# A change to a kernel

A Trainium2 kernel in raw Bass. Each change is traced through the code before it is run; then its result is given, and at the end why.

## The inputs

From the reference program:

~~~python
kernel_name = 'mk_dlrm_tower_d1_rec_4e8d9b'
~~~

The reference program's inputs, by name, type and shape:

~~~text
r_x: float32 [1024, 2048]
ids: int32 [1024, 4]
tbl_0: float32 [10000, 4]
tbl_1: float32 [1000000, 4]
tbl_2: float32 [1000, 4]
tbl_3: float32 [1000000, 4]
W_top1: float32 [2560, 512]
b_top1: float32 [512]
W_top2: float32 [512, 256]
b_top2: float32 [256]
W_top3: float32 [256, 1]
L0_rec_er_W1: float32 [2048, 2048]
L0_rec_er_b1: float32 [2048]
L0_rec_er_g1: float32 [2048]
L0_rec_er_be1: float32 [2048]
L0_rec_er_W2: float32 [2048, 2048]
L0_rec_er_b2: float32 [2048]
L0_rec_ei_W1: float32 [2048, 2048]
L0_rec_ei_b1: float32 [2048]
L0_rec_ei_g1: float32 [2048]
L0_rec_ei_be1: float32 [2048]
L0_rec_ei_W2: float32 [2048, 2048]
L0_rec_ei_b2: float32 [2048]
L0_rec_Wq_r: float32 [512, 512]
L0_rec_bq_r: float32 [512]
L0_rec_Wq_i: float32 [512, 512]
L0_rec_bq_i: float32 [512]
L0_rec_Wk_r: float32 [512, 512]
L0_rec_bk_r: float32 [512]
L0_rec_Wk_i: float32 [512, 512]
L0_rec_bk_i: float32 [512]
L0_rec_Wv_r: float32 [512, 512]
L0_rec_bv_r: float32 [512]
L0_rec_Wv_i: float32 [512, 512]
L0_rec_bv_i: float32 [512]
L0_rec_Wo_r: float32 [512, 512]
L0_rec_bo_r: float32 [512]
L0_rec_Wo_i: float32 [512, 512]
L0_rec_bo_i: float32 [512]
L0_rec_int_Wr: float32 [4, 512, 512]
L0_rec_int_Wi: float32 [4, 512, 512]
L0_rec_meas_Mr: float32 [512, 512]
L0_rec_meas_Mi: float32 [512, 512]
L0_rec_post_W: float32 [512, 512]
L0_rec_post_b: float32 [512]
L0_rec_post_g: float32 [512]
L0_rec_post_be: float32 [512]
~~~

## The kernel

This version passes the check below. Parts that the changes do not touch are left out, as marked.

~~~python
from contextlib import ExitStack
import concourse.bass as bass
from concourse import mybir
F32 = mybir.dt.float32
F32R = mybir.dt.float32r
I32 = mybir.dt.int32
U32 = mybir.dt.uint32
ALU = mybir.AluOpType
ACT = mybir.ActivationFunctionType
AX_X = mybir.AxisListType.X
P = 128
BATCH, IN, HID, D, N, OUT, TOP = 1024, 2048, 2048, 512, 4, 512, 512
HEADS, HD = 8, 64
HALF = 512
HALVES = BATCH // HALF
BT = HALF // P
KX = IN // P
KH = HID // P
KD = D // P
STEPS = 2 * HALVES
RING = 4
G = 4
LN_EPS = 1e-5
EPS = 1e-8
TINY = 2.0 ** -84
SCALE = HD ** -0.5
RAW_STEP = KX + 4 * KH + N * KH + 3 * KD
USE_STEP = 4 * KH + N * KH + 3 * KD
SET0_STEP = 2 + 2 + 6
SET1_STEP = 2 + 4 + 2 + 6
STREAMS = N * 4 * KD
RAW_MIX = STREAMS + 2 * KX
RAW_MIX0 = STEPS * RAW_STEP
USE_MIX0 = STEPS * USE_STEP
TAIL0 = HALVES * RAW_MIX
# ... lines 36 to 42 left out
SET0_ALL, SET1_ALL = HALVES * SET0_MIX + 36, HALVES * SET1_MIX + 28
UNITS = 2 * BT
BLOCK = P // N
BLOCKS = HALF // BLOCK
ZBUF = 5
AHEAD_DENSE = 6
TAIL_QUADS = 7
ENC_COLS = 3 * KH
MIX_COLS = 2 * KD + 2 * KD + 4 + 2 + 2
class Count:
    def __init__(self, sem, start=0):
        self.sem, self.start, self.n = sem, start, 0
# ... lines 55 to 62 left out
def build(nc, enc_w, xs, enc_rows, enc_cols, wo, int_w, post_w, top1, top2, mix_cols, post_row,
          ids, tables, y):
    ctx = ExitStack()
    with ctx:
        def sem(name):
            return ctx.enter_context(nc.semaphore(name))
        address = [(nc.sbuf_base + 31) // 32 * 32]
        def place(name, shape, dtype, offset=None):
            size = 4
            for d in shape[1:]:
                size *= d
            if offset is None:
                offset = address[0]
                address[0] += (size + 31) // 32 * 32
            return nc.alloc_sbuf_tensor_at(name, shape, dtype, offset=offset)
# ... lines 78 to 84 left out
        KB = 1024
        at_in = [place(f"at_in{c}", [P, BT, D], F32, a0 + (24 + 32 * c) * KB) for c in range(2)]
        rstage = place("rstage", [P, 2, BT, D], F32, s0)
        top_part = [place(f"top_part{i}", [P, 4, HALF], F32, s0 + (16 - 8 * i) * KB) for i in range(HALVES)]
# ... lines 89 to 91 left out
        sup = place("sup", [P, BT, 2, D], F32, s0 + 24 * KB)
# ... lines 93 to 95 left out
        hid2 = [place(f"hid2_{h}", [P, 2, HALF], F32, s0 + 4 * h * KB) for h in range(HALVES)]
# ... lines 97 to 100 left out
        aa = place("aa", [P, 2, D], F32, s0 + 60 * KB)
        stage2 = place("stage2", [P, BT, D], F32, s0 + 40 * KB)
        q0 = address[0]
# ... lines 104 to 110 left out
        cc = place("cc", [P, 6, 256], F32, q0 + 16 * KB)
        ww = place("ww", [P, N, 256], F32, q0 + 22 * KB)
        c2 = place("c2", [P, 2, 256], F32, q0 + 26 * KB)
        pre_raw = place("pre_raw", [P, 2, 512], F32, q0)
        pre_hi = place("pre_hi", [P, 2, 512], F32R, q0 + 4 * KB)
# ... lines 116 to 122 stand in the diff
        nsum = place("nsum", [P, HALF], F32, q0 + 26 * KB)
        y_sb = place("y_sb", [1, BATCH], F32, s0 + 16 * KB)
# ... lines 125 to 133 left out
        tail_z = [stage, stage2]
        junk = stage[:, 0, :]
        cols = place("cols", [P, ENC_COLS], F32)
        mcols = place("mcols", [P, MIX_COLS], F32)
        prow = rows[:, 0:OUT]
        pm = rows[:, OUT:HID].rearrange("p (a d) -> p a d", d=256)
        ident = place("ident", [P, P], F32)
# ... lines 141 to 147 stand in the diff
        ids_sb = place("ids_sb", [P, 8 * N], I32)
# ... lines 149 to 155 stand in the diff
        enc_lo = nc.dram_tensor("enc_lo_scratch", [2, USE_STEP, P, 512], F32).ap()
        turned_strength = nc.dram_tensor("strength_scratch", [BT, P, N, N], F32).ap()
        late_lo = nc.dram_tensor("late_lo_scratch", [EARLY, P, 512], F32).ap()
        att = nc.dram_tensor("att_scratch", [HALVES, 2, N, BT, P, D], F32).ap()
# ... lines 160 to 167 left out
        chunk_used = sem("chunk_used")
        block_done = sem("block_done")
        turned = sem("turned")
        bank_free = [sem("banks0_free"), sem("banks1_free")]
        h_done = sem("h_done")
        rows_loaded, cols_loaded = sem("rows_loaded"), sem("cols_loaded")
        consts = sem("consts")
# ... lines 175 to 198 left out
        sup_step = sem("sup_step")
# ... lines 200 to 202 left out
        sup_sq, sup_sum, sup_root = sem("sup_sq"), sem("sup_sum"), sem("sup_root")
# ... lines 204 to 206 left out
        folds = sem("folds")
        z_loaded = [sem(f"z_loaded{i}") for i in range(ZBUF)]
        z_squared, z_summed, z_seeded, z_rooted = sem("z_squared"), sem("z_summed"), sem("z_seeded"), sem("z_rooted")
        blocks_built, zeros_found = sem("blocks_built"), sem("zeros_found")
        u_done, v_done, p_done, g_done, q_done = sem("u_done"), sem("v_done"), sem("p_done"), sem("g_done"), sem("q_done")
# ... lines 212 to 217 stand in the diff
        WO_AT, INT_AT, TOP1_AT = 0, 2 * KD, 2 * KD + 8 * N
        POST_AT, TOP2_AT = TOP1_AT + KD + KX, TOP1_AT + KD + KX + 3 * KD
# ... lines 220 to 233 left out
        def _(sp):
# ... lines 235 to 389 left out
            def tail_quad(q):
                for j in range(RING):
                    src, width = ((post_w[q % 2, j], 512) if q < 4 else (post_w[2, j], 512) if q == 4 else
                                  (top1[j], 512) if q == 5 else (top2[j], 256))
                    reload(RAW_MIX0 + TAIL0 + 4 * q + j, j, src, LOWS_E1 + RING + HALVES * KX, width)
# ... lines 395 to 491 left out
            sp.wait_ge(sup_step, 12 + 6 * UNITS)
# ... lines 493 to 497 left out
            at = 2
            for g in range(ZBUF, BLOCKS):
                to = min((AHEAD_DENSE + g) // 2, KX // 2)
                dense_quads(1, at, max(at, to))
                at = max(at, to)
                block_load(g)
            for q in range(TAIL_QUADS):
                tail_quad(q)
        @block.gpsimd
        def _(pool):
            pool.memset(ident[:, :], 0.0).then_inc(consts, 1)
            pool.memset(epsc[:, 0:1], LN_EPS).then_inc(consts, 1)
# ... lines 510 to 516 stand in the diff
                pool.wait_ge(hi_done, chunk + 1)
                if stored is not None:
                    pool.wait_ge(lo_stored[stored[0]], 16 * stored[1] + 16)
                pool.tensor_tensor(lo, raw[:, j, 0:width], hi.bitcast(F32), ALU.subtract)\
# ... lines 521 to 532 left out
            def early_low(i):
# ... lines 534 to 536 left out
                width = early_item(i)[1]
# ... lines 538 to 626 left out
            def stream(n, last):
                square_sum(n * 2 + 1, 1)
                finish(n * 2, n, 0)
                if not last:
                    square_sum(n * 2 + 2, 0)
                finish(n * 2 + 1, n, 1, last)
# ... lines 633 to 635 left out
            dense = RAW_MIX0 + RAW_MIX + STREAMS
            def block_sum(g):
                pool.wait_ge(z_squared, g + 1)
                if g >= 2:
                    pool.wait_ge(u_done, g - 1)
# ... lines 641 to 654 stand in the diff
                pool.tensor_tensor(nsq[:, 0:4, :], nsq[:, 0:4, :], nsq[:, 4:8, :], ALU.add).then_inc(norm_step, 1)
                pool.wait_ge(norm_step, 3 * j + 1)
                pool.tensor_tensor(nsq[:, 0:2, :], nsq[:, 0:2, :], nsq[:, 2:4, :], ALU.add).then_inc(norm_step, 1)
# ... lines 658 to 664 stand in the diff
                low(dense + 2 * k + 1, j, w_hi[:, j, :], w_lo[:, j, :])
            for k in range(4):
                dense_low(k)
            block_sum(0)
# ... lines 669 to 681 stand in the diff
            for j in range((BLOCKS - 5) // 2 + 1, BLOCKS // 2):
                norm_sums(j)
        @block.scalar
        def _(act):
# ... lines 686 to 704 left out
            def high_part(dst, s, b, bias):
                if bias is None:
                    ins = act.activation(dst, bank(s, b), ACT.Copy)
# ... lines 708 to 726 left out
            def early_high(i):
# ... lines 728 to 730 left out
                width = early_item(i)[1]
                act.activation(pre_hi[:, i % 2, 0:width], pre_raw[:, i % 2, 0:width], ACT.Identity)\
                    .then_inc(pre_hi_done, 1)
            def encoder_step(t, tiles=None, last_step=False):
# ... lines 735 to 753 left out
                else:
# ... lines 755 to 761 stand in the diff
                prepare(ACT.Gelu, t * 2 + 1)
                act.dma_start(rows[:, 0:3 * D], enc_rows[t % 2, :, HID:HID + 3 * D].broadcast_to([P, 3 * D]))\
# ... lines 764 to 766 left out
                for k in range(KH):
                    act.wait_ge(turned, t * KH + (k + 1))
                    act.wait_ge(tmp_done, t * KH + (k + 1))
                    act.activation(gf[:, k % 2, :], bank(1, k % 4), ACT.Gelu,
                                   scale=cols[:, k:k + 1], bias=cols[:, KH + k:KH + k + 1])
                    act.activation(a_hi[:, k, :], bank(1, k % 4), ACT.Gelu,
                                   scale=cols[:, k:k + 1], bias=cols[:, KH + k:KH + k + 1])\
# ... lines 774 to 778 left out
                for n in range(N):
                    q0 = c1 + (n + 1) * KH, u1 + (n + 1) * KH
# ... lines 781 to 832 left out
            def stream(half, n, tile=None, units=False, last=False):
                cn = n * 16 + (RAW_MIX0 + half * RAW_MIX)
                un = n * 16 + (USE_MIX0 + half * RAW_MIX)
                def stream_highs(q):
                    for j in range(RING):
                        at = WO_AT + 4 * q + j if q < 2 else n * 8 + (INT_AT + 4 * (q - 2) + j)
                        high(cn + (4 * q + j), un + (4 * q + j), j, w_hi[:, j, :], lo=(late_lo[at], j))
                stream_highs(0)
                for c in range(2):
                    for k in range(KD):
                        act.wait_ge(turned, n * 8 + (f0 + half * (8 * N) + 4 * c + k + 1))
                        high_part(a_hi[:, 8 * c + k, :], 1 - c, k, None)
                if not last:
                    at_load(half, n + 1)
                if units:
                    magnitudes(n * 2 + 1, 1)
                for c in range(2):
                    stream_highs(c + 1)
                    act.wait_ge(chunk_used, un + (4 * c + 8))
                    for k in range(KD):
                        high_part(a_hi[:, 4 + 4 * c + k, :], 1 - c, k, mcols[:, KD * c + k:KD * c + k + 1])
                act.wait_ge(block_done, n * 2 + (half * (2 * N) + 9 * STEPS + 1))
                act.wait_ge(ri_stored[0], n * 16 + (half * (16 * N) + 16))
                for b in range(BT):
                    act.activation(rstage[:, 0, b, :], bank(1, b), ACT.Copy).then_inc(bank_free[1], 1)
                stream_highs(3)
                if tile is not None:
                    softmax(tile)
                if units and not last:
                    magnitudes(n * 2 + 2, 0)
                act.wait_ge(chunk_used, un + 20)
                act.wait_ge(ri_stored[1], n * 16 + (half * (16 * N) + 16))
                for b in range(BT):
                    act.activation(rstage[:, 1, b, :], bank(0, b), ACT.Copy).then_inc(bank_free[0], 1)
# ... lines 867 to 892 left out
            for i in range(N):
                act.dma_start(sT[i * BLOCK:(i + 1) * BLOCK, :, :].rearrange("b (t q) j -> b t q j", q=N),
                              turned_strength[:, :, i, :].rearrange("t (q b) j -> b t q j", b=BLOCK))\
                    .then_inc(strength_loaded, 16)
            act.wait_ge(ao_stored, (BT * G + 3 * (BT - 1)) * 32 + 32)
            for i, count in enumerate((BT - 1 + G // 2, G // 2)):
# ... lines 899 to 917 stand in the diff
                for c in range(2):
# ... lines 919 to 931 stand in the diff
                    lo = None if j % 2 else (late_lo[TOP1_AT + KD + k], j)
                    at = q0 + 2 * k + j % 2
                    high(RAW_MIX0 + at, USE_MIX0 + at, j, w_hi[:, j, :], lo=lo)
            def block_squares(g):
                act.wait_ge(z_loaded[g % ZBUF], 64 * (g // ZBUF) + 64)
                if g >= 2:
                    act.wait_ge(z_summed, g - 1)
                act.activation(zsq[:, g % 2], zt[:, g % ZBUF], ACT.Square).then_inc(z_squared, 1)
            def block_roots(g):
# ... lines 941 to 950 stand in the diff
                act.activation(a_hi[:, 8:16, 2 * BLOCK * j:2 * BLOCK * (j + 1)], turned_sup, ACT.Copy).then_inc(st_high, 1)
                if j:
                    act.wait_ge(norm_step, 3 * j)
                act.activation(nsq[:, :, :], turned_sup, ACT.Square).then_inc(norm_in, 1)
# ... lines 955 to 991 stand in the diff
                    act.wait_ge(tmp_done, STEPS * KH + 4 * h + (k + 1))
                    act.activation(gf[:, k % 2, :], tail_z[h][:, k, :], ACT.Sqrt)
                    act.activation(a_hi[:, 8 * h + k, :], tail_z[h][:, k, :], ACT.Sqrt).then_inc(h_done, 1)
            def deviation(h):
                act.wait_ge(var_done, (STEPS + 1 + h) * BT)
                act.activation(ln[:, 0, :], mv[:, :, 1], ACT.Sqrt, bias=epsc[:, 0:1]).then_inc(sd_done, 1)
            def post_gelu(h):
                for k in range(KD):
# ... lines 1000 to 1016 stand in the diff
            act.activation(nrm[:, 2:4, :], nrm[:, 2:4, :], ACT.Sqrt, bias=epsc[:, 1:2]).then_inc(sup_root, 1)
# ... lines 1018 to 1020 left out
            prepare(ACT.Gelu, 2 * STEPS)
            tail_highs(5)
# ... lines 1023 to 1032 stand in the diff
        @block.tensor
        def _(pe):
            pe.sem_inc(chunk_used, RING)
            for s in range(2):
                pe.sem_inc(bank_free[s], 4)
# ... lines 1038 to 1041 left out
            def act_stationary(s, hi, lo, j, start, stop):
# ... lines 1043 to 1046 left out
            def weight_stationary(s, hi, lo, j, start, stop, tiles=4):
# ... lines 1048 to 1051 left out
            def banks(s, value, n=4):
                pe.wait_ge(bank_free[s], value + (n - 1))
            def turn(s, b, srcs):
                for i, src in enumerate(srcs):
                    last = pe.transpose(bank(s, b)[:, i * P:(i + 1) * P], src, ident[:, :])
                last.then_inc(turned, 1)
            def encoder_step(t, again):
                c0, f0, f1 = t * RAW_STEP, t * (4 * SET0_STEP) + 1, t * (4 * SET1_STEP) + 1
                def split(chunk, use, j):
# ... lines 1061 to 1072 left out
                for m in range(1, 4):
                    s = m % 2
                    banks(s, (f0, f1)[s] + 4 * (m // 2))
                    for k in range(KX):
                        split(c0 + (2 * KX + KH * (m - 1) + k), KX * m + k, k % RING)
                        act_stationary(s, a_hi[:, k, :], a_lo[:, k, :], k % RING, k == 0, k == KX - 1)\
                            .then_inc(chunk_used, 1)
                c1 = c0 + (2 * KX + 3 * KH)
                def turn_hidden(k):
# ... lines 1082 to 1088 stand in the diff
                    s = n % 2
                    banks(s, (f0 + 8, f1 + 24)[s] + 4 * (n // 2))
                    for k in range(KH):
# ... lines 1092 to 1094 left out
                        weight_stationary(s, a_hi[:, k, :], a_lo[:, k, :], k % RING, k == 0, k == KH - 1)\
                            .then_inc(chunk_used, 1)
# ... lines 1097 to 1099 left out
                for w in range(3):
                    for n in range(N):
                        s = n % 2
                        banks(s, (f0 + 16, f1 + 32)[s] + (8 * w + 4 * (n // 2)))
                        for k in range(KD):
# ... lines 1105 to 1108 left out
                            if n == N - 1:
                                last.then_inc(chunk_used, 1)
                        if n < N - 1:
                            last.then_inc(block_done, 1)
            with pe.Fori(0, 2) as t:
                encoder_step(t, False)
            with pe.Fori(2, STEPS) as t:
                encoder_step(t, True)
            f0 = 4 * STEPS * SET0_STEP + 1
# ... lines 1118 to 1125 stand in the diff
                        pe.wait_ge(hi_done, chunk[0] + (k + 1))
                        pe.wait_ge(lo_loaded[k], chunk[1] + 16 * lo_round(chunk[2], k))
                    args = (s, a_hi[:, base + k, :], a_lo[:, base + k, :], k, start and k == 0, stop and k == KD - 1)
                    last = way(*args, tiles) if way is weight_stationary else way(*args)
                    if release:
                        last.then_inc(chunk_used, 1)
                if done is not None:
                    last.then_inc(done, 1)
# ... lines 1134 to 1161 left out
            def dense(half):
                banks(1, f1 + half * (SET1_MIX + 4) + 16 * N)
                for k in range(KX):
                    dense_step(half, k)
            def turn_sup(e0, e1):
                pe.wait_ge(sup_step, 12 + 6 * UNITS)
                for c in range(2):
                    banks(c, (e0, e1)[c])
                    for k in range(KD):
                        turn(c, k, [sup[:, b, c, k * P:(k + 1) * P] for b in range(BT)])
            def block_sums(g):
                pe.wait_ge(blocks_built, g + 1)
                pe.wait_ge(u_done, g + 1)
# ... lines 1175 to 1181 stand in the diff
                pe.wait_ge(zeros_found, g + 1)
                if g:
# ... lines 1184 to 1190 stand in the diff
                    pe.wait_ge(st_free, g // 2)
                    pe.wait_ge(norm_in, g // 2)
# ... lines 1193 to 1217 stand in the diff
                pe.wait_ge(st_free, BLOCKS // 2)
# ... lines 1219 to 1258 stand in the diff
            dense(0)
            streams(1)
            e0, e1 = f0 + HALVES * SET0_MIX, f1 + 2 * 16 * N + 4
            turn_sup(e0, e1)
            cosines(e0, e1)
# ... lines 1264 to 1274 stand in the diff
            step = Count(dve_step)
            def link(ins):
                ins.then_inc(dve_step, 1)
                dve.wait_ge(dve_step, step.next())
            def low_part(lo, hi, s, b, bias):
                if bias is None:
                    ins = dve.tensor_tensor(lo, bank(s, b), hi.bitcast(F32), ALU.subtract)
                else:
                    ins = dve.scalar_tensor_tensor(out=lo, in0=bank(s, b), scalar=bias, in1=hi.bitcast(F32),
# ... lines 1284 to 1445 left out
            def stream(half, n, pieces):
                hn = n * 16 + (h0 + half * (16 * N))
                for c in range(2):
                    for k in range(KD):
                        dve.wait_ge(h_done, hn + (4 * c + k + 1))
                        low_part(a_lo[:, 8 * c + k, :], a_hi[:, 8 * c + k, :], 1 - c, k, None)
                for c in range(2):
                    pieces[c]()
                    for k in range(KD):
                        dve.wait_ge(h_done, hn + (8 + 4 * c + k + 1))
                        low_part(a_lo[:, 4 + 4 * c + k, :], a_hi[:, 4 + 4 * c + k, :], 1 - c, k,
                                 mcols[:, KD * c + k:KD * c + k + 1])
                pieces[2]()
                dve.wait_ge(block_done, n * 2 + (9 * STEPS + half * (2 * N) + 2))
                for b in range(BT):
                    dve.tensor_tensor(rstage[:, 0, b, :], rstage[:, 0, b, :], bank(1, b), ALU.subtract)\
                        .then_inc(bank_free[1], 1)
            def dense(half):
                dve.wait_ge(chunk_used, USE_MIX0 + RING + (half + 1) * RAW_MIX)
                if half:
                    dve.wait_ge(ri_stored[1], 2 * 16 * N + 16)
                for k in range(4):
                    dve.tensor_scalar(top_part[half][:, k, :], bank(1, k),
                                      mcols[:, 4 * KD + k:4 * KD + k + 1], None, ALU.add).then_inc(bank_free[1], 1)
# ... lines 1470 to 1562 left out
            hs = h0 + HALVES * 16 * N
            m0 = 4 * STEPS * SET0_STEP + 4 + HALVES * SET0_MIX
            m1 = 4 * STEPS * SET1_STEP + HALVES * SET1_MIX
            d0 = 9 * STEPS + HALVES * 2 * N
            used = USE_MIX0 + RING + TAIL0
            def transposes():
                for c in range(2):
                    for k in range(KD):
                        dve.wait_ge(h_done, hs + (4 * c + k + 1))
                        low_part(a_lo[:, 4 * c + k, :], a_hi[:, 4 * c + k, :], c, k, None)
            def block_units(g):
                dve.wait_ge(z_rooted, g + 1)
                yg, tg = y0[:, g % 2, :], yz[:, g % 2, :]
                link(dve.tensor_tensor(tg, aa[:, g % 2, :], tg, ALU.mult))
                link(dve.scalar_tensor_tensor(out=yg, in0=tg, scalar=-3.0, in1=yg, op0=ALU.add, op1=ALU.mult))
                dve.tensor_tensor(uz[:, g % 2], zt[:, g % ZBUF], y0[:, g % 2:g % 2 + 1, :].broadcast_to([P, 2, D]),
                                  ALU.mult).then_inc(u_done, 1)
            def block_products(g):
                dve.wait_ge(v_done, g + 1)
                if g >= 2:
                    dve.wait_ge(g_done, g - 1)
                dve.tensor_tensor(pp[:, g % 2], ps[:, 0:2, :], uz[:, g % 2], ALU.mult).then_inc(p_done, 1)
# ... lines 1585 to 1596 left out
            block_units(0)
            dve.wait_ge(sup_sq, 2 * BT)
# ... lines 1599 to 1604 stand in the diff
                    block_products(i)
                if i + 1 < BLOCKS:
# ... lines 1607 to 1616 stand in the diff
                    dve.tensor_tensor(a_lo[:, dst + k, :], gf[:, k % 2, :], a_hi[:, dst + k, :].bitcast(F32),
# ... lines 1618 to 1624 stand in the diff
                    dve.wait_ge(bank_free[0], m0 + (8 + 8 * h + k + 1))
                    dve.tensor_tensor(z[:, k, :], z[:, k, :], z[:, k, :], ALU.mult).then_inc(dve_step, 1)
                    step.next()
                for k in range(4):
                    dve.wait_ge(dve_step, step.now - 3 + k)
                    dve.wait_ge(bank_free[1], m1 + (8 + 4 * h + k + 1))
                    dve.tensor_tensor(z[:, k, :], z[:, k, :], meas_q[:, k, :], ALU.add).then_inc(amp_in, 1)
                split(8 * h, h, 8 + 4 * h)
            def post(h):
                if h:
                    dve.wait_ge(chunk_used, used + 5 * KD)
# ... lines 1636 to 1645 stand in the diff
                norm_scales(1, h + (STEPS + 1))
                for b in range(BT):
                    z = tail_z[h][:, b, :]
# ... lines 1649 to 1655 stand in the diff
            def top(h):
                if h:
                    dve.wait_ge(chunk_used, used + 6 * KD)
# ... lines 1659 to 1677 stand in the diff
            link(dve.reciprocal(nrm[:, 0:2, :], nrm[:, 2:4, :]))
            measure(1)
# ... lines 1680 to 1736 left out
~~~

## The check

Each version is built for the chip and then run in the instruction-level simulator with its race detector on. The run must end, and the outputs must be finite and agree with the reference within bounds. A version can fail by a data race, a semaphore race, a deadlock, NaN or inf, wrong values, a read of memory that it has not written, or a refusal by the build. The simulator fills memory that was never written with NaN and refuses most reads of bytes that still belong to an earlier tile. The race detector takes semaphore waits and drains, with what follows from them, as order. Queue order serves between TensorE's matmuls and transposes, except in the row-tile case below; on another engine it does not order a compute instruction's write after an earlier compute instruction's read, whatever the distance. It also counts as data races, when nothing orders them, two engines on one PSUM bank and 32-partition quadrant, reads included; two matmuls from different row tiles of one tiling mode into one bank and quadrant; and two Pool instructions in which different Q7 cores both read or both write the same 16 partitions, the cores being counted from each operand's start partition. A wait on an engine's compute instruction covers its earlier compute instructions. Most reads of SBUF or PSUM bytes last written under another tensor's name are refused, padding included.

## Change 1, to the kernel above

~~~diff
--- before.py
+++ after.py
@@ -116,7 +116,7 @@
         pre_lo = place("pre_lo", [P, 2, 512], F32R, q0 + 8 * KB)
         uz = place("uz", [P, 2, 2, D], F32, q0)
         zm = place("zm", [P, 3, D], F32, q0 + 8 * KB)
-        sblock = place("sblock", [P, 3, P], F32, q0 + 14 * KB)
+        sblock = place("sblock", [P, 4, P], F32, q0 + 14 * KB)
         y0 = place("y0", [P, 2, D], F32, q0 + 16 * KB)
         yz = place("yz", [P, 2, D], F32, q0 + 20 * KB)
         nsq = place("nsq", [P, 8, 2 * BLOCK], F32, q0 + 24 * KB)
@@ -141,7 +141,7 @@
         stats = place("stats", [P, BT, 4, 6], F32)
         mv = place("mv", [P, BT, 2], F32)
         ln = place("ln", [P, 3, BT], F32)
-        epsc = place("epsc", [P, 4], F32)
+        epsc = place("epsc", [P, 6], F32)
         warm = place("warm", [P, 1], F32)
         mx = place("mx", [P, 2, G * N, 2], F32)
         nrm = place("nrm", [P, 4, BT], F32)
@@ -149,7 +149,7 @@
         strength = place("strength", [P, 8, N, N], F32)
         sh = place("sh", [P, N * N], F32)
         sT = place("sT", [P, BLOCKS, N], F32)
-        fold = place("fold", [P, 2, BLOCK], F32)
+        fold = place("fold", [P, BLOCK], F32)
         ps = ctx.enter_context(nc.psum_tensor("ps", [P, 8, 512], F32))
         qkv = nc.dram_tensor("qkv_scratch", [STEPS, 3, N, BT, P, D], F32).ap()
         ri = nc.dram_tensor("ri_scratch", [HALVES, N, 2, BT, P, D], F32).ap()
@@ -212,6 +212,7 @@
         st_done, st_high, st_free = sem("st_done"), sem("st_high"), sem("st_free")
         norm_in, norm_step, norm_out, norm_read = sem("norm_in"), sem("norm_step"), sem("norm_out"), sem("norm_read")
         post_done, top_done, top2_done = sem("post_done"), sem("top_done"), sem("top2_done")
+        mi_done = sem("mi_done")
         h2_done, y_stored = sem("h2_done"), sem("y_stored")
         bank = lambda s, b: ps[:, 4 * s + b, :]
         block = ctx.enter_context(nc.Block())
@@ -510,7 +511,9 @@
             pool.memset(epsc[:, 1:2], EPS).then_inc(consts, 1)
             pool.memset(epsc[:, 2:3], TINY).then_inc(consts, 1)
             pool.memset(epsc[:, 3:4], 1.0).then_inc(consts, 1)
-            pool.wait_ge(consts, 5)
+            pool.memset(epsc[:, 4:5], 4.0 * TINY).then_inc(consts, 1)
+            pool.memset(epsc[:, 5:6], 0.0).then_inc(consts, 1)
+            pool.wait_ge(consts, 7)
             pool.affine_select(out=ident[:, :], in_=ident[:, :], compare_op=ALU.not_equal, fill=1.0,
                                base=0, pattern=[[-1, P]], channel_multiplier=1).then_inc(consts, 1)
             def low(chunk, j, hi, lo, width=512, stored=None):
@@ -641,14 +644,16 @@
                 pool.tensor_tensor(aa[:, g % 2, :], zsq[:, g % 2, 0, :], zsq[:, g % 2, 1, :], ALU.add)\
                     .then_inc(z_summed, 1)
             def block_strength(g):
+                if g >= 4:
+                    pool.wait_ge(g_done, g - 3)
+                pool.tensor_tensor(sblock[:, g % 4, :].rearrange("p (j b) -> p j b", b=BLOCK),
+                                   sT[:, g, :, None].broadcast_to([P, N, BLOCK]),
+                                   fold[:, None, :].broadcast_to([P, N, BLOCK]), ALU.mult).then_inc(blocks_built, 1)
+            def block_zeros(g):
+                pool.wait_ge(z_summed, g + 1)
                 if g >= 3:
                     pool.wait_ge(g_done, g - 2)
-                pool.tensor_tensor(sblock[:, g % 3, :].rearrange("p (j b) -> p j b", b=BLOCK),
-                                   sT[:, g, :, None].broadcast_to([P, N, BLOCK]),
-                                   fold[:, 0:1, :].broadcast_to([P, N, BLOCK]), ALU.mult).then_inc(blocks_built, 1)
-            def block_zeros(g):
-                pool.wait_ge(z_summed, g + 1)
-                pool.tensor_scalar(zm[:, g % 3, :], aa[:, g % 2, :], 0.0, 4.0, ALU.is_equal, ALU.mult)\
+                pool.tensor_tensor(zm[:, g % 3, :], aa[:, g % 2, :], epsc[:, 5:6].broadcast_to([P, D]), ALU.is_equal)\
                     .then_inc(zeros_found, 1)
             def norm_sums(j):
                 pool.wait_ge(norm_in, j + 1)
@@ -658,7 +663,7 @@
                 pool.wait_ge(norm_step, 3 * j + 2)
                 pool.tensor_tensor(nsum[:, 2 * BLOCK * j:2 * BLOCK * (j + 1)], nsq[:, 0, :], nsq[:, 1, :], ALU.add)\
                     .then_inc(norm_step, 1)
-            pool.wait_ge(folds, 2)
+            pool.wait_ge(folds, 1)
             pool.wait_ge(strength_loaded, 16 * N)
             def dense_low(k):
                 j = (2 * k + 1) % RING
@@ -669,13 +674,13 @@
             at = 4
             for g in range(BLOCKS):
                 block_strength(g)
-                block_zeros(g)
-                if g + 1 < BLOCKS:
-                    block_sum(g + 1)
                 to = min(KX, AHEAD_DENSE - 1 + g if g < 1 else AHEAD_DENSE + g)
                 for k in range(at, to):
                     dense_low(k)
                 at = to
+                block_zeros(g)
+                if g + 1 < BLOCKS:
+                    block_sum(g + 1)
                 if g >= 5 and g % 2:
                     norm_sums((g - 5) // 2)
             assert at == KX
@@ -755,7 +760,7 @@
                     quads(0, 11)
                     softmax(tiles[0])
                     quads(11, 3 * KH // RING + 1)
-                act.wait_ge(consts, 6)
+                act.wait_ge(consts, 8)
                 prepare(ACT.Sqrt, t * 2)
                 act.wait_ge(var_done, (t + 1) * BT)
                 act.activation(ln[:, 0, :], mv[:, :, 1], ACT.Sqrt, bias=epsc[:, 0:1]).then_inc(sd_done, 1)
@@ -899,19 +904,28 @@
                 act.wait_ge(own_stored[i], 32 * count + 32)
             at_load(1, 0)
             dense_highs(0, 7, 8)
+            def norm_squares(first, last):
+                act.wait_ge(sup_step, 12 + 6 * last)
+                for i in range(first, last):
+                    b, c = i // 2, i % 2
+                    if i:
+                        act.wait_ge(sup_sq, i)
+                    act.activation(junk, sup[:, b, c, :], ACT.Square, accum_out=nrm[:, c, b:b + 1]).then_inc(sup_sq, 1)
             magnitudes(0, 0)
-            with act.Fori(0, N - 1) as n:
-                stream(1, n, units=True)
-            stream(1, N - 1, units=True, last=True)
+            for n in range(N):
+                stream(1, n, units=True, last=n == N - 1)
+                if n:
+                    norm_squares(2 * n - 2, 2 * n)
             tb = f0 + HALVES * 8 * N
             hs = STEPS * N * KD + HALVES * 16 * N
             m0 = 4 * STEPS * SET0_STEP + 4 + HALVES * SET0_MIX
             m1 = 4 * STEPS * SET1_STEP + HALVES * SET1_MIX
             used = USE_MIX0 + RING + TAIL0
             d0 = 9 * STEPS + 2 * N * HALVES
-            def tail_highs(q, width=512):
+            def tail_highs(q, first=0, last=RING):
+                width = 256 if q == TAIL_QUADS - 1 else 512
                 at = (POST_AT + 4 * (q % 2) if q < 4 else POST_AT + 8 if q == 4 else TOP1_AT if q == 5 else TOP2_AT)
-                for j in range(RING):
+                for j in range(first, last):
                     high(RAW_MIX0 + TAIL0 + 4 * q + j, USE_MIX0 + TAIL0 + 4 * q + j, j, w_hi[:, j, 0:width], width,
                          lo=(late_lo[at + j, :, 0:width], j))
             def transposes():
@@ -919,13 +933,6 @@
                     for k in range(KD):
                         act.wait_ge(turned, tb + (4 * c + k + 1))
                         high_part(a_hi[:, 4 * c + k, :], c, k, None)
-            def norm_squares(first, last):
-                act.wait_ge(h_done, hs + 8)
-                for i in range(first, last):
-                    b, c = i // 2, i % 2
-                    if i:
-                        act.wait_ge(sup_sq, i)
-                    act.activation(junk, sup[:, b, c, :], ACT.Square, accum_out=nrm[:, c, b:b + 1]).then_inc(sup_sq, 1)
             def dense_high(k):
                 q0 = RAW_MIX + STREAMS
                 for j in (2 * k % RING, (2 * k + 1) % RING):
@@ -941,10 +948,10 @@
                 act.wait_ge(z_summed, g + 1)
                 if g >= 2:
                     act.wait_ge(u_done, g - 1)
-                act.activation(y0[:, g % 2, :], aa[:, g % 2, :], ACT.Abs_reciprocal_sqrt, bias=epsc[:, 2:3])\
-                    .then_inc(z_seeded, 1)
+                act.activation(y0[:, g % 2, :], aa[:, g % 2, :], ACT.Abs_reciprocal_sqrt, scale=4.0,
+                               bias=epsc[:, 4:5]).then_inc(z_seeded, 1)
                 act.wait_ge(z_seeded, g + 1)
-                act.activation(yz[:, g % 2, :], y0[:, g % 2, :], ACT.Square).then_inc(z_rooted, 1)
+                act.activation(yz[:, g % 2, :], y0[:, g % 2, :], ACT.Square, scale=2.0).then_inc(z_rooted, 1)
             def pair_high(j):
                 turned_sup = bank(0, 3).rearrange("p (x b) -> p x b", b=2 * BLOCK)
                 act.wait_ge(st_done, 2 * j + 2)
@@ -955,37 +962,39 @@
             dense_high(0)
             dense_high(1)
             transposes()
-            norm_squares(0, 4)
             dense_high(2)
+            norm_squares(2 * BT - 2, 2 * BT)
+            dense_high(3)
             block_squares(0)
-            dense_high(3)
-            norm_squares(4, 8)
             block_roots(0)
+            dense_high(4)
             block_squares(1)
-            dense_high(4)
-            block_squares(2)
             block_roots(1)
             dense_high(5)
             dense_high(6)
             for i in range(BLOCKS + 2):
-                if i + 3 < BLOCKS:
-                    block_squares(i + 3)
-                if i + 2 < BLOCKS:
-                    block_roots(i + 2)
                 if AHEAD_DENSE + i + 1 < KX:
                     dense_high(AHEAD_DENSE + i + 1)
+                elif AHEAD_DENSE + i + 1 == KX:
+                    tail_highs(0, 0, 2)
+                elif AHEAD_DENSE + i == KX:
+                    tail_highs(0, 2, 4)
+                if i + 2 < BLOCKS:
+                    block_squares(i + 2)
+                    block_roots(i + 2)
                 if i >= 3 and i % 2:
                     pair_high((i - 3) // 2)
             def measure(h):
-                act.wait_ge(block_done, d0 + 2 * h + 1)
+                act.wait_ge(chunk_used, used + 8 * h + KD)
                 for k in range(4):
                     act.activation(tail_z[h][:, k, :], bank(0, k), ACT.Copy).then_inc(bank_free[0], 1)
                 tail_highs(2 * h + 1)
-                tail_highs(2 * h + 2)
+                act.wait_ge(mi_done, h + 1)
                 if h:
                     act.wait_ge(amp_in, 4)
                 for k in range(4):
                     act.activation(meas_q[:, k, :], bank(1, k), ACT.Square).then_inc(bank_free[1], 1)
+                tail_highs(2 * h + 2)
             def amplitude(h):
                 for k in range(4):
                     act.wait_ge(amp_in, h * 4 + (k + 1))
@@ -1000,17 +1009,16 @@
                     act.wait_ge(turned, tb + 8 + 4 * h + (k + 1))
                     act.wait_ge(tmp_done, STEPS * KH + 8 + 4 * h + (k + 1))
                     for dst in (gf[:, k % 2, :], a_hi[:, 8 * h + 4 + k, :]):
-                        ins = act.activation(dst, bank(0, k), ACT.Gelu,
+                        ins = act.activation(dst, bank(1, k), ACT.Gelu,
                                              scale=mcols[:, 2 * KD + k:2 * KD + k + 1],
                                              bias=mcols[:, 3 * KD + k:3 * KD + k + 1])
-                    ins.then_inc(bank_free[0], 1)
+                    ins.then_inc(bank_free[1], 1)
             def top(h):
                 for k in range(4):
-                    act.wait_ge(bank_free[1], m1 + (20 + 4 * h + k + 1))
+                    act.wait_ge(bank_free[0], m0 + (24 + 4 * h + k + 1))
                     act.wait_ge(tmp_done, STEPS * KH + 16 + 4 * h + (k + 1))
                     act.activation(gf[:, k % 2, :], tail_z[h][:, k, :], ACT.Relu)
                     act.activation(a_hi[:, 8 * h + k, :], tail_z[h][:, k, :], ACT.Relu).then_inc(h_done, 1)
-            tail_highs(0)
             measure(0)
             amplitude(0)
             act.wait_ge(sup_sum, 1)
@@ -1023,10 +1031,10 @@
             post_gelu(0)
             deviation(1)
             post_gelu(1)
-            tail_highs(6, 256)
+            tail_highs(6)
             top(0)
             top(1)
-            act.wait_ge(bank_free[1], 4 * STEPS * SET1_STEP + 4 + SET1_ALL)
+            act.wait_ge(bank_free[0], 4 * STEPS * SET0_STEP + 4 + SET0_ALL)
             act.wait_ge(bank_free[0], 4 * STEPS * SET0_STEP + 4 + SET0_ALL)
             act.dma_start(y.rearrange("b o -> o b"), y_sb[:, :]).then_inc(y_stored, 16)
             act.wait_ge(y_stored, 16)
@@ -1082,7 +1090,7 @@
                     pe.wait_ge(normed, t * (4 * BT) + BT * (k // 4 + 1))
                     pe.wait_ge(bank_free[1], f1 + (8 + k))
                     turn(1, k % 4, [hid[:, b, k * P:(k + 1) * P] for b in range(BT)])
-                pe.wait_ge(consts, 6)
+                pe.wait_ge(consts, 8)
                 for k in range(4):
                     turn_hidden(k)
                 for n in range(N):
@@ -1118,8 +1126,8 @@
             f1 = 4 * STEPS * SET1_STEP + 1
             def lo_round(halves, j):
                 return 2 * USE_ROUNDS + halves * (4 * N + (8 if j % 2 == 0 else 0)) + 1
-            def product(way, s, base, start, stop, chunk=None, release=True, done=None, tiles=4, ready=None):
-                for k in range(KD):
+            def product(way, s, base, start, stop, chunk=None, release=True, done=None, tiles=4, ready=None, steps=range(KD)):
+                for k in steps:
                     if ready is not None:
                         pe.wait_ge(tmp_done, ready + k + 1)
                     if chunk is not None:
@@ -1175,7 +1183,7 @@
                 if g:
                     pe.wait_ge(p_done, g)
                 for c in range(2):
-                    last = pe.matmul(bank(0, c), sblock[:, g % 3, :], uz[:, g % 2, c, :], start=True, stop=True)
+                    last = pe.matmul(bank(0, c), sblock[:, g % 4, :], uz[:, g % 2, c, :], start=True, stop=True)
                 last.then_inc(v_done, 1)
             def block_gains(g):
                 pe.wait_ge(p_done, g + 1)
@@ -1184,7 +1192,7 @@
                     pe.wait_ge(q_done, g)
                 for c in range(2):
                     pe.matmul(bank(0, 2), ident[:, :], pp[:, g % 2, c, :], start=(c == 0), stop=False)
-                pe.matmul(bank(0, 2), sblock[:, g % 3, :], zm[:, g % 3, :], start=False, stop=True).then_inc(g_done, 1)
+                pe.matmul(bank(0, 2), sblock[:, g % 4, :], zm[:, g % 3, :], start=False, stop=True).then_inc(g_done, 1)
             def block_turn(g):
                 pe.wait_ge(q_done, g + 1)
                 if g >= 2 and g % 2 == 0:
@@ -1193,25 +1201,31 @@
                 for x in range(8):
                     at = 2 * BLOCK * x + BLOCK * (g % 2)
                     last = pe.matmul(bank(0, 3)[:, at:at + BLOCK], qq[:, g % 2, x // KD, P * (x % KD):P * (x % KD + 1)],
-                                     fold[:, 1, :], start=True, stop=True)
+                                     fold[:, :], start=True, stop=True)
                 last.then_inc(st_done, 1)
+            def tail_chunk(q):
+                return RAW_MIX0 + TAIL0 + 4 * q, 16 * q, HALVES
             def cosines(e0, e1):
                 banks(1, e1 + 4)
                 for k in range(AHEAD_DENSE):
                     dense_step(1, k)
                 banks(0, e0 + 4)
-                pe.wait_ge(folds, 2)
+                pe.wait_ge(folds, 1)
                 for i in range(BLOCKS + 2):
                     if i < BLOCKS:
                         block_sums(i)
                     if AHEAD_DENSE + i < KX:
                         dense_step(1, AHEAD_DENSE + i)
+                    elif 0 < AHEAD_DENSE + i - KX <= KD:
+                        k = AHEAD_DENSE + i - KX - 1
+                        if k == 0:
+                            banks(1, e1 + 8)
+                        product(weight_stationary, 1, 4, True, False, tail_chunk(0), False, steps=(k,))
                     if i >= 2:
                         block_turn(i - 2)
                     if 1 <= i <= BLOCKS:
                         block_gains(i - 1)
             def tails(e0, e1):
-                cm = [(RAW_MIX0 + TAIL0 + 4 * q, 16 * q, HALVES) for q in range(TAIL_QUADS)]
                 split = STEPS * KH + 2
                 pe.wait_ge(p_done, BLOCKS)
                 pe.wait_ge(q_done, BLOCKS)
@@ -1219,40 +1233,41 @@
                 pe.wait_ge(norm_in, BLOCKS // 2)
                 for h in range(HALVES):
                     r, i = 8 * h, 8 * h + 4
+                    if h:
+                        banks(1, e1 + 12)
+                        product(weight_stationary, 1, i, True, False, tail_chunk(2), False)
                     banks(0, e0 + 4 + 8 * h)
-                    product(weight_stationary, 0, r, True, True, cm[2 * h], False, block_done)
-                    banks(1, e1 + 8 + 4 * h)
+                    product(weight_stationary, 0, r, True, True)
+                    product(weight_stationary, 1, r, False, True, tail_chunk(2 * h + 1), False, mi_done)
+                    banks(0, e0 + 8 + 8 * h)
                     if h == 0:
                         pe.wait_ge(norm_step, 3 * (BLOCKS // 2))
                         for t in range(BT):
-                            last = pe.matmul(bank(1, 3)[:, t:t + 1], nsum[:, t * P:(t + 1) * P], epsc[:, 3:4],
+                            last = pe.matmul(bank(0, 3)[:, t:t + 1], nsum[:, t * P:(t + 1) * P], epsc[:, 3:4],
                                              start=True, stop=True)
                         last.then_inc(norm_out, 1)
                         pe.wait_ge(norm_read, 1)
-                    product(weight_stationary, 1, i, True, False)
-                    banks(0, e0 + 8 + 8 * h)
-                    product(weight_stationary, 0, i, True, True, cm[2 * h + 1], False, block_done)
-                    product(weight_stationary, 1, r, False, True)
+                    product(weight_stationary, 0, i, True, True)
+                banks(1, e1 + 16)
+                product(act_stationary, 1, 0, True, True, tail_chunk(4), False, post_done, ready=split)
                 banks(0, e0 + 20)
-                product(act_stationary, 0, 0, True, True, cm[4], False, post_done, ready=split)
-                banks(1, e1 + 16)
-                product(act_stationary, 1, 8, True, True, ready=split + 4)
+                product(act_stationary, 0, 8, True, True, ready=split + 4)
                 for h in range(HALVES):
                     pe.wait_ge(normed, h * BT + (STEPS * 4 * BT + BT))
+                    banks(1, e1 + 20 + 4 * h)
+                    for k in range(KD):
+                        turn(1, k, [tail_z[h][:, b, k * P:(k + 1) * P] for b in range(BT)])
                     banks(0, e0 + 24 + 4 * h)
-                    for k in range(KD):
-                        turn(0, k, [tail_z[h][:, b, k * P:(k + 1) * P] for b in range(BT)])
-                    banks(1, e1 + 20 + 4 * h)
-                    product(weight_stationary, 1, 8 * h + 4, True, True, None if h else cm[5], h == 1,
+                    product(weight_stationary, 0, 8 * h + 4, True, True, None if h else tail_chunk(5), h == 1,
                             None if h else top_done, ready=split + 8 + 4 * h)
                 for h in range(HALVES):
-                    banks(h, (e0 + 32, e1 + 28)[h])
-                    product(weight_stationary, h, 8 * h, True, True, None if h else cm[6], h == 1,
+                    banks(1 - h, (e1 + 28, e0 + 32)[h])
+                    product(weight_stationary, 1 - h, 8 * h, True, True, None if h else tail_chunk(6), h == 1,
                             None if h else top2_done, tiles=2, ready=split + 16 + 4 * h)
                 for h in range(HALVES):
                     pe.wait_ge(h2_done, h * 2 + 2)
                     for k in range(2):
-                        last = pe.matmul(bank(h, 2)[0:1, :], mcols[:, MIX_COLS - 2 + k:MIX_COLS - 1 + k],
+                        last = pe.matmul(bank(1 - h, 2)[0:1, :], mcols[:, MIX_COLS - 2 + k:MIX_COLS - 1 + k],
                                          hid2[h][:, k, :], start=(k == 0), stop=(k == 1))
                     last.then_inc(block_done, 1)
             streams(0)
@@ -1264,11 +1279,9 @@
             tails(e0, e1)
         @block.vector
         def _(dve):
-            dve.wait_ge(consts, 6)
-            dve.tensor_reduce(fold[:, 0, :], ident[:, :].rearrange("p (i b) -> p b i", b=BLOCK), AX_X, ALU.add)\
+            dve.wait_ge(consts, 8)
+            dve.tensor_reduce(fold[:, :], ident[:, :].rearrange("p (i b) -> p b i", b=BLOCK), AX_X, ALU.add)\
                 .then_inc(folds, 1)
-            dve.wait_ge(folds, 1)
-            dve.tensor_scalar(fold[:, 1, :], fold[:, 0, :], 0.25, None, ALU.mult).then_inc(folds, 1)
             dve.sem_inc(tmp_done, 2)
             for b in range(BT):
                 dve.sem_inc(stored[b], 16)
@@ -1599,6 +1612,8 @@
             dve.tensor_tensor(nrm[:, 2, :], nrm[:, 0, :], nrm[:, 1, :], ALU.add).then_inc(dve_step, 1)
             step.next()
             for i in range(BLOCKS + 2):
+                if i == KX - AHEAD_DENSE:
+                    dense(1)
                 if i >= 2:
                     block_weighted(i - 2)
                 if i < BLOCKS:
@@ -1607,10 +1622,8 @@
                     block_units(i + 1)
                 if i >= 3 and i % 2:
                     pair_low((i - 3) // 2)
-                if i == KX - AHEAD_DENSE + 1:
-                    dense(1)
             dve.wait_ge(norm_out, 1)
-            dve.tensor_copy(nrm[:, 3, :], bank(1, 3)[:, 0:BT]).then_inc(norm_read, 1)
+            dve.tensor_copy(nrm[:, 3, :], bank(0, 3)[:, 0:BT]).then_inc(norm_read, 1)
             def split(dst, h, order):
                 for k in range(4):
                     dve.wait_ge(h_done, hs + (order + k + 1))
@@ -1618,7 +1631,7 @@
                                       ALU.subtract).then_inc(tmp_done, 1)
             def measure(h):
                 z = tail_z[h]
-                dve.wait_ge(block_done, d0 + 2 * h + 2)
+                dve.wait_ge(chunk_used, used + 8 * h + 2 * KD)
                 for k in range(4):
                     dve.tensor_tensor(z[:, k, :], z[:, k, :], bank(0, k), ALU.subtract).then_inc(bank_free[0], 1)
                 for k in range(4):
@@ -1636,10 +1649,10 @@
                 else:
                     dve.wait_ge(post_done, 1)
                 for b in range(BT):
-                    dve.scalar_tensor_tensor(out=tail_z[h][:, b, :], in0=bank(h, b), scalar=nrm[:, h, b:b + 1],
-                                             in1=prow, op0=ALU.mult, op1=ALU.add).then_inc(bank_free[h], 1)
+                    dve.scalar_tensor_tensor(out=tail_z[h][:, b, :], in0=bank(1 - h, b), scalar=nrm[:, h, b:b + 1],
+                                             in1=prow, op0=ALU.mult, op1=ALU.add).then_inc(bank_free[1 - h], 1)
                 for b in range(BT):
-                    dve.wait_ge(bank_free[h], (m0 + 20, m1 + 16)[h] + (b + 1))
+                    dve.wait_ge(bank_free[1 - h], (m1 + 16, m0 + 20)[h] + (b + 1))
                     dve.bn_stats(stats[:, b, 0, :], tail_z[h][:, b, :]).then_inc(stats_done, 1)
             def post_norm(h):
                 dve.wait_ge(stats_done, h * BT + (4 * BT * STEPS + BT))
@@ -1649,7 +1662,7 @@
                     dve.tensor_scalar(z, z, ln[:, 1, b:b + 1], ln[:, 2, b:b + 1], ALU.mult, ALU.add).then_inc(normed, 1)
             def post_gelu(h):
                 for k in range(KD):
-                    dve.wait_ge(bank_free[0], m0 + (24 + 4 * h + k + 1))
+                    dve.wait_ge(bank_free[1], m1 + (20 + 4 * h + k + 1))
                     at = 8 * h + 4 + k
                     dve.tensor_tensor(a_lo[:, at, :], gf[:, k % 2, :], a_hi[:, at, :].bitcast(F32),
                                       ALU.subtract).then_inc(tmp_done, 1)
@@ -1659,19 +1672,19 @@
                 else:
                     dve.wait_ge(top_done, 1)
                 for k in range(4):
-                    dve.tensor_tensor(tail_z[h][:, k, :], bank(1, k), top_part[h][:, k, :], ALU.add)\
-                        .then_inc(bank_free[1], 1)
+                    dve.tensor_tensor(tail_z[h][:, k, :], bank(0, k), top_part[h][:, k, :], ALU.add)\
+                        .then_inc(bank_free[0], 1)
             def hidden(h):
                 if h:
                     dve.wait_ge(chunk_used, used + 7 * KD)
                 else:
                     dve.wait_ge(top2_done, 1)
                 for k in range(2):
-                    dve.tensor_scalar(hid2[h][:, k, :], bank(h, k), mcols[:, 4 * KD + 4 + k:4 * KD + 5 + k], 0.0,
+                    dve.tensor_scalar(hid2[h][:, k, :], bank(1 - h, k), mcols[:, 4 * KD + 4 + k:4 * KD + 5 + k], 0.0,
                                       ALU.add, ALU.max).then_inc(h2_done, 1)
             def out(h):
-                dve.wait_ge(block_done, d0 + 5 + h)
-                dve.tensor_copy(y_sb[:, h * HALF:(h + 1) * HALF], bank(h, 2)[0:1, :]).then_inc(bank_free[h], 4)
+                dve.wait_ge(block_done, d0 + 1 + h)
+                dve.tensor_copy(y_sb[:, h * HALF:(h + 1) * HALF], bank(1 - h, 2)[0:1, :]).then_inc(bank_free[1 - h], 4)
             dve.sem_inc(sup_sum, 1)
             measure(0)
             dve.wait_ge(sup_root, 1)
~~~

### Trace

1. Hunks in order.
- `sblock` grows to 4 slots. `epsc` grows to 6 columns. `fold` becomes [P, 32]. `mi_done` is added.
- Pool adds two `consts` memsets. Strength blocks use `g % 4`. Zeros use `is_equal` against `epsc[:, 5:6]` and move after the dense lows.
- ACT moves `norm_squares` into the half-1 streams and unrolls that loop. `tail_highs(0)` moves into the block loop. Squares and roots are re-timed, y0/yz are rescaled, and `measure` gets new waits.
- PE puts the quad-0 imaginary product on set 1 inside `cosines`, moves the norm matmul to bank(0,3), and swaps sets in the tail.
- DVE drops the 0.25 fold, moves `dense(1)` to the start of trip 10, and swaps banks and waits.
- No SP line changes.

2. Space. `sblock` is 4·128·4 = 2048 B at q0+14 KB and ends at 16 KB, where `y0` begins. `zm` is 6 KB at q0+8 KB and ends at 14 KB. Neither overlaps its neighbour.

3. `consts`. The memsets are ident plus six `epsc` columns, 7 in all, and the select makes 8. Pool waits 7; ACT, PE and DVE wait 8. The counts agree.

4. Arithmetic. The seed becomes 0.5/sqrt(aa+TINY), and `Square` with scale 2 gives 1/(aa+TINY). `(tg-3)*yg` is then about -1/sqrt(aa) instead of -2/sqrt(aa). Products shrink from 4x to 1x, zeros from 4 to 1, and the fold from 0.25 to 1. For aa = 0 the seed is 2^41, which is finite. The scale is consistent, and it also shows that `qq` is the gain times the unnormalised block, since a `uz` factor would need a different constant.

5. Pool slots. `sblock` slot g%4 waits `g_done >= g-3`, which covers gains(g-4); at g = 4 that is 1. `zm` slot g%3 waits `g-2`, which covers gains(g-3). Does sum(g) overwrite `aa` under zeros(g-2)? zeros(g-1) first waits `z_summed >= g`, and sum(g-1) was issued after zeros(g-2), so that wait covers it.

6. `norm_squares` waits 12+12 = 24 for units 0 and 1, up to 60 for all eight. The increments of `sup_step` within a unit, and the users of `stage` (through `junk`) in half 1, are left out. Nothing is concluded from them.

7. Set 1 counts from m1: sup turns 4, dense(1) 8, squares 12 and 16, post(0) 20, GELUs 24 and 28, out(0) 32. PE waits `e1+8`, `+12`, `+16`, `+20`, `+24`, `+28`, which mean m1 plus the same numbers. Set 0 from m0: 4, copy 8, subtract 12, 16, 20, post(1) 24, top 28 and 32, out(1) 36. The waits and `SET0_ALL` match.

8. `chunk_used` in the tail. After quad 0's real product it is used+4, and after `product(0, i)` used+8, matching `measure` in ACT and DVE; h = 1 gives 12 and 16. Post, top and top2 give 20, 24 and 28. `block_done` now rises only for the two outputs, matching `d0+1+h`. The norm matmul in bank(0,3) follows `banks(0, e0+8)`, and `norm_read` precedes the next product.

9. The set 1 group opened in `cosines` starts at PE trip 11 (6+11-16-1 = 0) after `banks(1, e1+8)`. DVE `dense(1)` at trip 10 needs dense_step 15 from PE trip 9. That step needs ACT dense_high(15), trip 8, and Pool dense_low(15), trip 10, before zeros(10). No cycle here.

10. First ACT trips. At i = 0 come dense_high(7), squares(2), roots(2). roots(2) needs Pool's sum(2), trip 1, whose lows 5 and 6 have their highs. At middle trip i = 5, roots(7) needs Pool trip 6, whose zeros(6) needs `g_done` 4, gains(3), PE trip 4. That can proceed.

11. ACT trip 9: `AHEAD_DENSE + i + 1 == KX` gives 6+9+1 = 16, so `tail_highs(0, 0, 2)` is issued before `block_squares(11)` and `block_roots(11)`. The slots free after dense step 14, so weight space is no obstacle. Who loads the raw tail chunks? SP's `tail_quad(0)`, through `reload`. SP reaches it only after `for g in range(ZBUF, BLOCKS)` has issued every `block_load(g)`, the last with g = 15.

12. When can SP issue `block_load(15)`? `zt` has 5 slots and 15 % 5 = 0, the slot of block 10. The bodies of `block_load` and `block_weighted` are left out. The printed scaling shows that the weighting needs the original block. `uz` has only two slots, and units(i) overwrites that of block i-2 in DVE trip i-1, before `block_weighted(i-2)`, so `zt` must be the source. Safe reuse therefore needs weighted(10), `q_done >= 11`.

13. Following that wait: weighted(10) runs in DVE trip 12 and needs gains(10). PE issues gains(10) in trip 11, after `block_sums(11)`, which has `pe.wait_ge(u_done, g + 1)`, i.e. 12. The twelfth `u_done` comes from units(11), DVE trip 10, which waits `z_rooted >= 12`. That is ACT's roots(11), behind `tail_highs(0, 0, 2)` of ACT trip 9. The cycle is ACT high of tail chunk 0, SP load of tail chunk 0, SP block_load(15), weighted(10), gains(10), sums(11), units(11), roots(11), ACT.

14. Could the raw chunk arrive earlier? The printed SP loop caps `to` at KX // 2 = 8, so dense quads end at g = 10; the later trips load blocks only, and `tail_quad` follows. Block_load(14) needs only weighted(9), with sums(10) and roots(10) of ACT trip 8, so it passes; 15 is the first that cannot. In the earlier version `tail_highs(0)` followed the whole ACT loop, so all roots were issued first.

15. The swapped sets, slot counts and scale close. The first failure is the step 13 cycle, independent of timing if `block_load` guards the last reader of `zt`. If it guarded only `u_done`, the cycle would open, but weighting would then be unprotected. The forecast is a deadlock.

Verdict before the run: it deadlocks (chance of passing: 13 in 100).

### Result

The version was refused by the build.

~~~text
AssertionError: tensor_tensor on nc.gpsimd: is_equal with in0 dt.float32, in1 dt.float32 and out dt.float32 has no Pool-engine datapath: with a floating-point out the Pool engine runs only pow, or add, subtract and mult on floating-point inputs (neuron-cc: NCC_IBIR766 "the Pool engine only supports pow/add/subtract/mult for float TensorTensor", or NCC_IXCG966 / NCC_IXCG083 when in0 is a 32- or 64-bit integer); use nc.vector.tensor_tensor
  line 1747, in kernel: build(nc, tables=tables, y=y, **args)
  line 507, in build: @block.gpsimd
  line 681, in _: block_zeros(g)
  line 656, in block_zeros: pool.tensor_tensor(zm[:, g % 3, :], aa[:, g % 2, :], epsc[:, 5:6].broadcast_to([P, D]), ALU.is_equal)\
~~~

## Trying a fix

The message says that `tensor_tensor` on `nc.gpsimd` has no Pool datapath for `is_equal` with `in0`, `in1` and `out` all float32; only pow, add, subtract and mult are allowed there. The call is in `block_zeros(g)`, where the change compares `aa[:, g % 2, :]` with the broadcast zero column `epsc[:, 5:6]`. The earlier line was a `tensor_scalar` with 0.0, 4.0, `ALU.is_equal` and `ALU.mult`, and that form built. A repair has to supply a mark of 1.0 where the squared magnitude is zero and 0.0 elsewhere, since the fold is no longer scaled by 0.25. The `tensor_scalar` form with 1.0 in place of 4.0 gives exactly that on Pool, so the waits and the engine's order stay. The other changed Pool `tensor_tensor`, in `block_strength`, uses `ALU.mult`, which is allowed.

~~~diff
--- before.py
+++ after.py
@@ -654,5 +654,5 @@
                 if g >= 3:
                     pool.wait_ge(g_done, g - 2)
-                pool.tensor_tensor(zm[:, g % 3, :], aa[:, g % 2, :], epsc[:, 5:6].broadcast_to([P, D]), ALU.is_equal)\
+                pool.tensor_scalar(zm[:, g % 3, :], aa[:, g % 2, :], 0.0, 1.0, ALU.is_equal, ALU.mult)\
                     .then_inc(zeros_found, 1)
             def norm_sums(j):
~~~

The instruction form built before and only its immediate differs, so the refusal should go; `consts` still counts 8 and `zeros_found` is unchanged. The cycle of step 13 is untouched: `tail_highs(0, 0, 2)` stands before `block_roots(11)`, while SP loads the tail chunks after `block_load(15)`, which likely waits for `block_weighted(10)`. The refusal hid that, so a deadlock is the likely next result. Chance of passing: 8 in 100.

The patched version deadlocked.

~~~text
DeadlockException: Deadlock detected!
simulate(): machine quiescent with 7 timeline(s) still parked — deadlock:
  Core 0: DVE waits for ACT, ACT waits for SP, SP waits for DVE.
  The program has branches, so an instruction said to be still to come may never run.
  Core 0: DVE is stuck at I-21987 (TensorTensor, kernel.py:1607): norm_in (Sem201) is 3 and must be >= 4. ACT I-11134 (Activation, kernel.py:961) would add 1, but comes 9 instructions after I-11118, where ACT is stuck; 4 more instructions would add to it.
  Core 0: ACT is stuck at I-11118 (Activation, kernel.py:707): raw_loaded0 (Sem100) is 3264 and must be >= 3280. SP I-3761 (DMACopy, kernel.py:242) would add 16, but comes 13 instructions after I-3745, where SP is stuck; 6 more instructions would add to it.
[cut]
~~~

### A second try, on top of the first

The refusal of the first try is gone; the run now shows the fault behind it, in the order of steps 11 to 13. ACT waits for `raw_loaded0` 3280 in `tail_highs(0, 0, 2)` of trip 9. DVE waits for `norm_in` 4, which `pair_high(3)` adds later in that trip. SP waits for DVE and loads the chunk afterwards; its stuck copy is likely in `block_load(13)`, needing `block_weighted(8)`.

SP must reach past `block_load(15)`, so `block_weighted(10)`, DVE trip 12, must pass first. DVE trip 11 before it needs `block_roots(12)` and `pair_high(4)`, the latter in ACT trip 11; `block_gains(10)` stands in PE trip 11, behind the first tail product. A repair therefore moves the ACT highs to trips 12 and 13 and the PE products to trips 12 to 15, still inside the loops. The tail of the message is cut.

~~~diff
--- before.py
+++ after.py
@@ -976,7 +976,7 @@
                 if AHEAD_DENSE + i + 1 < KX:
                     dense_high(AHEAD_DENSE + i + 1)
-                elif AHEAD_DENSE + i + 1 == KX:
+                elif AHEAD_DENSE + i == KX + 2:
                     tail_highs(0, 0, 2)
-                elif AHEAD_DENSE + i == KX:
+                elif AHEAD_DENSE + i == KX + 3:
                     tail_highs(0, 2, 4)
                 if i + 2 < BLOCKS:
@@ -1217,6 +1217,6 @@
                     if AHEAD_DENSE + i < KX:
                         dense_step(1, AHEAD_DENSE + i)
-                    elif 0 < AHEAD_DENSE + i - KX <= KD:
-                        k = AHEAD_DENSE + i - KX - 1
+                    elif 1 < AHEAD_DENSE + i - KX <= KD + 1:
+                        k = AHEAD_DENSE + i - KX - 2
                         if k == 0:
                             banks(1, e1 + 8)
~~~

At ACT trip 12, `block_roots(13)` and `pair_high(4)` are already issued, and PE trip 11 reaches `block_gains(10)` without a tail chunk. DVE can then finish `block_weighted(10)`, SP can pass its last block load, and the tail chunks arrive. All chunk and bank counts keep their order. The remaining risks are the unseen users of `stage` under the moved `norm_squares`, left-out waits on banks or slots, and a race in the swapped tail. Chance of passing: 60 in 100.

The patched version passed the check.

The run confirms the whole patch, which was not run on a chip. It cures the refusal and the circular wait, and adds no wait. It gives up part of the earlier start: ACT's two halves move from trips 9 and 10 to 12 and 13, PE's products from 11 to 14 to 12 to 15. The second try's two hunks were not tested apart from each other. `epsc[:, 5:6]` stays set but unused.

"in the order of steps 11 to 13" is loose: DVE stopped at `norm_in`, in trip 9, before `block_units(11)`. What `pair_low` and `block_load` wait for is a guess at left-out lines.

## Why change 1 failed

By the message, a Pool `tensor_tensor` with a floating-point output runs only `pow`, or add, subtract and mult on floating-point inputs. Before the change the comparison was a `tensor_scalar`, a form that the build accepts. The try keeps that form and sets its second constant to 1.0, which fits the unscaled fold.

The second fault is one of order. Each engine issues its instructions in program order, so a wait placed early holds back all later work of that engine. A wait for a load closes a circle when the loading engine first needs the results of that later work. SP issues every `block_load` before `tail_quad(0)`. Before the change `tail_highs(0)` followed ACT's whole block loop and PE's tail products followed `cosines`, so nothing that the block loads needed stood behind a tail chunk. The last try restores that for the blocks that SP still has to load, and keeps both uses inside the loops.

On a chip. The build refuses this version, so no program exists and nothing reaches a chip.

The trace in hindsight. No step checked the new operator against its engine. Step 1 names `is_equal` against `epsc[:, 5:6]`, step 4 checks only the value of the zero mask and step 5 only its slots and order. The other printed Pool `tensor_tensor` calls use `ALU.subtract`, `ALU.add` or `ALU.mult`; that contrast should have raised the question, though only the message states the rule.

Step 15 and the verdict named a deadlock as the first failure, but a build refusal comes before it. Once the refusal was mended, the deadlock showed, with ACT held in trip 9 as steps 11 and 13 say. The circle closed sooner than step 13 traced it. DVE stopped at a wait for the `norm_in` increment of `pair_high(3)`, which stands at the end of the same ACT trip. Step 14 says of `block_load(14)` that "it passes" and that 15 is the first that cannot; both are wrong if `block_load` guards the last reader of `zt`. That left out this wait, and also that `block_weighted(9)` of DVE trip 11 follows `block_units(11)` of trip 10, which needs the same `block_roots(11)` as step 13. With DVE held in trip 9, `block_weighted(9)` of trip 11 is never reached, and SP was likely held at `block_load(13)` already. The patched version takes both ACT's highs and PE's products out of the circle; moving only ACT's would have left PE trip 11 with a tail product in front of `block_gains(10)`.

To carry over. When a change swaps the instruction form or operator on the Pool engine, check that operator with its input and output dtypes before tracing order. By the message, a float32 comparison in Pool `tensor_tensor` is refused. When a use of loaded data moves earlier, list everything that the loading engine issues before that load, and check on every engine that nothing it needs stands behind the moved use.
